# A change to a kernel

A Trainium2 kernel in raw Bass. Each change is traced through the code before it is run; then its result is given, and at the end why.

## The inputs

From the reference program:

~~~python
kernel_name = 'mk_vit_tower_d1_tok_img256_r4_9300f0'
~~~

The reference program's inputs, by name, type and shape:

~~~text
x: float32 [4, 1, 1024, 64]
L0_tok_d_gamma_batched: float32 [1024, 1024]
L0_tok_Wq: float32 [64, 64]
L0_tok_bq: float32 [64]
L0_tok_Wk: float32 [64, 64]
L0_tok_bk: float32 [64]
L0_tok_Wv: float32 [64, 64]
L0_tok_bv: float32 [64]
L0_tok_Wo: float32 [64, 64]
L0_tok_bo: float32 [64]
L0_tok_prelu_a: float32 []
L0_attn_Wx: float32 [64, 128]
L0_attn_bx: float32 [128]
L0_attn_Wbc: float32 [64, 256]
L0_attn_bbc: float32 [256]
L0_attn_Wd: float32 [64, 128]
L0_attn_bd: float32 [128]
L0_attn_Wy: float32 [128, 64]
L0_attn_by: float32 [64]
L0_ffn_gate_w: float32 [64, 16]
L0_ffn_gate_b: float32 [16]
L0_ffn_w1: float32 [16, 64, 128]
L0_ffn_w2: float32 [16, 64, 128]
L0_ffn_w3: float32 [16, 128, 64]
~~~

## The kernel

This version passes the check below. Parts that the changes do not touch are left out, as marked.

~~~python
from contextlib import ExitStack
import concourse.bass as bass
from concourse import mybir
F32 = mybir.dt.float32
BF16 = mybir.dt.bfloat16
I32 = mybir.dt.int32
ALU = mybir.AluOpType
ACT = mybir.ActivationFunctionType
AX_X = mybir.AxisListType.X
PE_ENGINE = mybir.EngineType.PE
SP_ENGINE = mybir.EngineType.SP
P = 128
NB, T, D = 4, 1024, 64
CH = 128
NE, HID = 16, 128
HALVES, UNITS = 2, 4
LAST = UNITS - 1
BH = NB // HALVES
CW = T // 2
JT = T // P
UT = BH * CW // P
TT = UT // BH
STEPS = JT
ALL_STEPS = UNITS * STEPS
# ... lines 25 to 27 left out
GB = 4
PAIRS = GB // 2
# ... lines 30 to 41 left out
ALL_GROUPS = ROUTED + DENSE
ALL_PAIRS = ALL_GROUPS // 2
EPS = 1e-5
LAST_TILES = 4
COMBINES = UT // LAST_TILES
D0, X0, B0, C0, SSMCOLS = 0, 128, 256, 384, 512
# ... lines 48 to 62 stand in the diff
MIX_LAG = 1
MIX_BUFS = 3
# ... lines 65 to 70 stand in the diff
ACT_BUFS = 4
WEIGHTS_AFTER = (-2, -2, -2, -2, -1, 3, 3, 6, 7, 7, 8, 8)
# ... lines 73 to 80 stand in the diff
RES_BUFS = 2
SPLIT = 3
LEAD = 2
DENSE_RUNS = (0, 0, 0, 32)
FIRST_TURN = 18
def items():
    order, e = [], 0
    for r, n in enumerate(DENSE_RUNS):
        order += [("dense", k) for k in range(e, e + n)]
        e += n
        if r < PARTS:
            order += [("routed", g) for g in range(r * GROUPS, (r + 1) * GROUPS)]
    return order
ITEMS = items()
# ... lines 95 to 102 stand in the diff
    units = ROUTED_UNITS if name in ROUTING else (DENSE_UNIT,) if name in DENSE_WORK else range(UNITS)
    return [u for u in units if m - unit_end(u) == BEAT[name][u == LAST]]
def scores_at(m):
    step = m // 2 if m % 4 == 2 else (m + 1) // 2
    return [step] if m % 4 in (2, 3) and 0 < step < ALL_STEPS else []
def pv_at(m):
    step = 2 * (m // 4 - 1) + m % 4
    return [step] if m % 4 < 2 and 0 <= step < ALL_STEPS else []
def piece_at(n):
    return n // PIECES - LEAD, n % PIECES
def expert_pieces_at(m):
    k = m - FFN_BEAT
    if not 0 <= k < len(FFN_RATES):
        return []
    first = sum(FFN_RATES[:k])
    return [piece_at(i) for i in range(first, first + FFN_RATES[k])]
# ... lines 119 to 134 left out
def build_layer(nc, xT, dgT, wqk, vecs, wssm, wgate, rows, wvo, wy, w12, w3, out):
    with ExitStack() as ctx:
        def sb(name, shape, dt=F32):
            return ctx.enter_context(nc.sbuf_tensor(name, shape, dt))
        def sem(name):
            return ctx.enter_context(nc.semaphore(name))
        slots_dram = [nc.dram_tensor(f"slots{r}", [GROUPS * GB * P, D], F32).ap() for r in range(PARTS)]
# ... lines 142 to 145 left out
        v = sb("v", [P, HALVES, JT, BH, D])
        mixed = sb("mixed", [P, MIX_BUFS, BH, CW])
        hT = sb("hT", [P, 2, CW])
        squares = sb("squares", [P, UT, D])
        n1 = sb("n1", [P, UT, D])
        n2 = sb("n2", [P, 2, UT, D])
        nT = sb("nT", [P, CW])
        relu_neg = nT
        stats = sb("stats", [P, 2, 3, UT])
        tnh = sb("tnh", [P, BH, CW])
        keep = sb("keep", [P, BH, CW])
        drive = sb("drive", [P, BH, CW])
        read = tnh
        state = sb("state", [P, BH, 2, CW])
        h = sb("h", [P, UNITS, UT, D])
# ... lines 161 to 167 stand in the diff
        der = sb("der", [P, NDER])
        row = sb("row", [P, NE])
        row_v = sb("row_v", [P, D])
        w12_sb = sb("w12_sb", [P, NE, 2 * HID])
        w12_shared = sb("w12_shared", [P, WEIGHT_BUFS, PAIRS, 2 * HID])
        w3_sb = sb("w3_sb", [P, NE * D])
        wvo_sb = mixed[0:D, 1, 1, 0:VCOLS]
        eps = sb("eps", [P, 1])
# ... lines 176 to 182 stand in the diff
        ones16 = sb("ones16", [P, NE])
        block_at = sb("block_at", [SHARED, NE])
        iota_i = sb("iota_i", [P, NE], I32)
        zeros = sb("zeros", [P, 256])
        logits = sb("logits", [P, UT, NE])
        best = sb("best", [P, 2, UT])
# ... lines 189 to 204 left out
        slots = sb("slots", [P, SLOT_BUFS, 2 * GB, D])
        slots_t = sb("slots_t", [P, 2, 2 * PAIRS, P])
# ... lines 207 to 211 left out
        dispatch = sb("dispatch", [P, 2, UT, NE])
        pick = xs[:, 0, :].bitcast(BF16).rearrange("p (e m) -> p e m", e=NE)
        spare_xs = xs[:, 1, :].bitcast(BF16)
        pieces = spare_xs[:, 0:CW].rearrange("p (t b c) -> p t b c", b=BH, c=D)
# ... lines 216 to 219 left out
        ring = ctx.enter_context(nc.psum_tensor("ring", [P, 4, CW], F32))
        acc = ctx.enter_context(nc.psum_tensor("acc", [P, CW], F32))
        side = ctx.enter_context(nc.psum_tensor("side", [P, 2, CW], F32))
        turn = ctx.enter_context(nc.psum_tensor("turn", [P, CW], F32))
        ld_wqk, ld_vec, ld_wvo, ld_small, ld_w3 = (sem(f"ld_{n}") for n in ("wqk", "vec", "wvo", "small", "w3"))
# ... lines 225 to 229 left out
        consts_pool, consts, der_done = sem("consts_pool"), sem("consts"), sem("der_done")
# ... lines 231 to 233 left out
        scores_done, mixed_done, pv_done = sem("scores_done"), sem("mixed_done"), sem("pv_done")
        relu_done, prelu_done = sem("relu_done"), sem("prelu_done")
        cen_done = [sem("cen1"), sem("cen2")]
        squared = [sem("squared1"), sem("squared2")]
        var_done = [sem("var1"), sem("var2")]
        std_done = [sem("std1"), sem("std2")]
        norm_done = [sem("norm1"), sem("norm2")]
        turned, nT_done = sem("turned"), sem("nT_done")
        d_done, x_done, b_done, c_done = sem("d_done"), sem("x_done"), sem("b_done"), sem("c_done")
# ... lines 243 to 249 stand in the diff
        spread_done, owner_row = sem("spread_done"), sem("owner_row")
        diff_done, half_done = sem("diff_done"), sem("half_done")
        raw_taken, scale_done = sem("raw_taken"), sem("scale_done")
        scattered = [sem(f"scattered{i}") for i in range(PARTS)]
        ld_slots = [sem(f"ld_slots{i}") for i in range(SLOT_BUFS)]
        sturned, sin_done = sem("sturned"), sem("sin_done")
# ... lines 256 to 266 left out
        dve_step = sem("dve_step")
        block = ctx.enter_context(nc.Block())
        def unit_of(u):
            return u // 2, u % 2
        def load_of_dg(th, j):
# ... lines 272 to 278 stand in the diff
        given_bank = side[:, 1, :]
        def spread_bank(e):
            if e % 2 == 1:
                return side[:, 1, :]
# ... lines 283 to 288 stand in the diff
            return turn[0:1, CW - SHARED:CW]
        def own_expert(block):
            return NE - 1 - block
        def hidden_banks(n):
            return ring[:, 2 * (n % 2):2 * (n % 2) + 2, :]
        def tiles(bank):
            return bank.rearrange("p (i d) -> p i d", d=D)
        KQ_ORDER = ("K0", "Q0", "K1", "Q1")
        def kq_bank(hh, name):
            if hh == 0:
                return side[:, 0 if name[0] == "K" else 1, :]
            return {"K0": turn[:, :], "Q0": side[:, 0, :], "K1": side[:, 1, :], "Q1": turn[:, :]}[name]
        def v_bank(hh, c):
            return (turn[:, :], acc[:, :])[c] if hh == 0 else side[:, c, :]
# ... lines 303 to 306 left out
        def _(sp):
            def load_x(hh, c):
                sp.dma_start(xs[:, hh, c * CW:(c + 1) * CW],
                             xT[hh * BH:(hh + 1) * BH, :, c * CW:(c + 1) * CW].rearrange("b d t -> (b d) t")
                             ).then_inc(ld_x[hh][c], 16)
            def load_dg(th, jj):
                sp.dma_start(dg[:, th, 2 * jj:2 * jj + 2, :],
                             dgT[2 * jj * P:(2 * jj + 2) * P, th * CW:(th + 1) * CW]
# ... lines 315 to 322 stand in the diff
                load_dg(0, jj)
            load_x(1, 0)
            load_x(1, 1)
            sp.dma_start(wgate_sb[:, :], wgate).then_inc(ld_small, 16)
            sp.dma_start(wssm_sb[:, :], wssm).then_inc(ld_small, 16)
            sp.dma_start(row[:, :], rows).then_inc(ld_small, 16)
            sp.dma_start(wy_sb[:, :], wy).then_inc(ld_small, 16)
            for jj in range(4):
                load_dg(1, jj)
            sp.wait_ge(consts, 1)
            for r in range(PARTS):
                flat = slots_dram[r].rearrange("(p z c) e -> p z (c e)", p=P, c=256 // D)
                sp.dma_start(flat, zeros[:, :].unsqueeze(1).broadcast_to([P, flat.shape[1], 256])).then_inc(zeroed, 16)
            for r in (0, D):
                sp.dma_start(w12_sb[r:r + D, :, :], w12.rearrange("(e d) c -> d e c", d=D)).then_inc(ld_w12, 16)
            sp.dma_start(w3_sb[:, :], w3).then_inc(ld_w3, 16)
            def load_slots(i):
                r, g = part_and_group(2 * i)
                if g == 0:
                    sp.wait_ge(scattered[r], 16 * 2 * UT)
                if i >= SLOT_BUFS:
                    sp.wait_ge(sturned, i - SLOT_BUFS + 1)
                sp.dma_start(slots[:, i % SLOT_BUFS, :, :],
                             slots_dram[r][g * GB * P:(g + 2) * GB * P, :]
                             .rearrange("(n p) c -> p n c", p=P)).then_inc(ld_slots[i % SLOT_BUFS], 16)
            def load_weights(k):
                r, g = part_and_group(SHARED_AT[k])
                if g == OWN_GROUPS:
                    sp.wait_ge(owner_done, r + 1)
# ... lines 352 to 354 left out
                if k >= WEIGHT_BUFS:
                    sp.wait_ge(hid_done, ROUTED_POS[SHARED_AT[k - WEIGHT_BUFS]] + 1)
                for j in range(GB):
                    sp.dma_start(w12_shared[rows_b(j % 2), k % WEIGHT_BUFS, j // 2, :],
                                 w12[bass.ds(owner[j] * D, D), :]).then_inc(ld_shared[k % WEIGHT_BUFS], 16)
            for k in range(len(SHARED_NO)):
                if WEIGHTS_AFTER[k] < 0:
                    load_weights(k)
            for n in range(ROUTED // 2):
                load_slots(n)
                for k in range(len(SHARED_NO)):
                    if WEIGHTS_AFTER[k] == n:
                        load_weights(k)
            def out_tiles(u, i0, n_tiles, b):
                hh, c = unit_of(u)
                t0, nt = c * TT + i0 // BH, n_tiles // BH
                sp.dma_start(
                    out[hh * BH + b, t0 * P:(t0 + nt) * P, :].rearrange("(t p) d -> p t d", p=P),
                    h[:, u, i0:i0 + n_tiles, :].rearrange("p (t b) d -> p t b d", b=BH)[:, :, b, :]).then_inc(out_done, 16)
            done = 0
            for u, m in OUT_ORDER:
                if u == DENSE_UNIT:
                    sp.wait_ge(summed, m + 1)
                else:
                    done += 1
                    sp.wait_ge(combined, done)
                for b in range(BH):
                    out_tiles(u, m * LAST_TILES, LAST_TILES, b)
            sp.wait_ge(out_done, 16 * BH * len(OUT_ORDER))
        @block.gpsimd
        def _(pool):
            n = [0]
            def link(ins):
                n[0] += 1
                ins.then_inc(consts_pool, 1)
                pool.wait_ge(consts_pool, n[0])
# ... lines 391 to 397 left out
            link(pool.memset(center_m[:, :], 0.0))
            link(pool.memset(center_m[0:D, 0:D], -1.0 / D))
            link(pool.memset(center_m[D:P, D:P], -1.0 / D))
            link(pool.tensor_tensor(center_m[:, :], center_m[:, :], ident[:, :], ALU.add))
# ... lines 402 to 410 left out
            pool.tensor_copy(block_at[:, :], iota_i[0:SHARED, :]).then_inc(consts, 1)
# ... lines 412 to 416 left out
            for b in range(BH):
# ... lines 418 to 423 left out
            def scatter(u):
# ... lines 425 to 428 left out
                for i in range(UT):
                    for k in range(2):
                        pool.indirect_dma_start(
                            out=slots_dram[r], out_offset=bass.IndirectOffsetOnAxis(ap=slot_i[:, r, k, i:i + 1], axis=0),
                            in_=n2[:, u % 2, i, :], in_offset=None).then_inc(scattered[r], 16)
# ... lines 434 to 450 left out
        def _(s):
            def take_kq(hh, name):
# ... lines 453 to 455 left out
                s.activation(kq_part(hh, name), kq_bank(hh, name), ACT.Identity, bias=vec[:, col:col + 1]).then_inc(kq_done, 1)
            def relus(u):
# ... lines 458 to 462 left out
                s.activation(hT[:, u % 2, :], acc[:, :], ACT.Relu, bias=vec[:, BO:BO + 1]).then_inc(relu_done, 1)
                s.activation(relu_neg[:, :], acc[:, :], ACT.Relu, scale=-1.0, bias=der[:, NEG_BO:NEG_BO + 1]).then_inc(relu_done, 1)
            def norm_squares(which, u):
                s.wait_ge(cen_done[which], u + 1)
# ... lines 467 to 470 left out
                if which == 1:
                    s.wait_ge(raw_taken, u + 1)
                rows_ = (turn[:, :], n2[:, u % 2].rearrange("p i d -> p (i d)"))[which]
                if u == LAST:
                    s.activation(squares[:, :, :].rearrange("p i d -> p (i d)"), rows_, ACT.Square).then_inc(squared[which], 1)
                    return
                for i in range(UT):
                    last = s.activation(squares[:, i, :], rows_[:, i * D:(i + 1) * D], ACT.Square, accum_out=stats[:, which, 0, i:i + 1])
                last.then_inc(var_done[which], 1)
            def take_raw(u):
# ... lines 481 to 487 stand in the diff
                             bias=eps[:, 0:1]).then_inc(std_done[which], 1)
            def scale_rows(u):
                s.wait_ge(scale_done, u + 1)
                s.wait_ge(raw_taken, u + 1)
                for i in range(UT):
                    last = s.activation(n2[:, u % 2, i, :], n2[:, u % 2, i, :], ACT.Copy, scale=stats[:, 1, 2, i:i + 1])
                last.then_inc(norm_done[1], 1)
            def load_table(u, n, func):
                s.activation(spare[:, 4 * u + n:4 * u + n + 1], eps[:, :], func)
            def take_turned(u):
                s.wait_ge(turned, u + 1)
                s.activation(nT[:, :], turn[:, :], ACT.Copy).then_inc(nT_done, 1)
            def take_d(u):
# ... lines 501 to 504 left out
                s.activation(tnh[:, :, :], side[:, :, :], ACT.Tanh, scale=0.5, bias=der[:, HALF_BD:HALF_BD + 1]).then_inc(tanh_done, 1)
                s.wait_ge(tanh_done, u + 1)
                s.activation(drive[:, :, :], tnh[:, :, :], ACT.Copy, scale=0.5, bias=0.5).then_inc(sig_done, 1)
            def take_keep(u):
                s.activation(keep[:, :, :], tnh[:, :, :], ACT.Copy, scale=-0.5, bias=0.5).then_inc(keep_done, 1)
            def take_h(u):
                s.wait_ge(h2_done, u + 1)
                s.activation(h[:, u].rearrange("p i d -> p (i d)"), side[:, 1, :], ACT.Copy).then_inc(h_done, 1)
            def take_x(u):
                s.wait_ge(x_turned, 1)
                s.activation(nT2[:, :], x_bank, ACT.Copy).then_inc(nT2_done, 1)
            def take_given():
                s.wait_ge(given_turned, 1)
                s.activation(given_t[:, :], given_bank, ACT.Copy).then_inc(given_done, 1)
            def take_sum(c):
                s.wait_ge(res_done, DENSE_POS[(c + 1) * NE - 1] + 1)
                s.activation(sum_t[:, c, :], sum_bank, ACT.Copy).then_inc(sum_done, 1)
            def half_tanhs(u):
                s.wait_ge(diff_done, u + 1)
                s.activation(half_tanh[:, u], diff[:, u], ACT.Tanh, scale=0.5).then_inc(half_done, 1)
            def take_slots(i):
# ... lines 526 to 532 stand in the diff
                    s.wait_ge(act_done, n - 1)
                s.activation(silu[:, n % 2], hidden_banks(n)[:, :, 0:PAIRS * P], ACT.Silu).then_inc(silu_done, 1)
            def take_result(i):
                s.wait_ge(res_done, ROUTED_POS[2 * i + 1] + 1)
                if i >= RES_BUFS:
                    s.wait_ge(stored[i % RES_BUFS], 16 * (i // RES_BUFS))
                s.activation(res[:, i % RES_BUFS].rearrange("p n d -> p (n d)"), result_bank, ACT.Copy).then_inc(res_read, 1)
# ... lines 540 to 543 left out
            def expert_piece(i, piece):
# ... lines 545 to 548 left out
                if piece == 1 and i == X_PAIR:
                    take_x(DENSE_UNIT)
                if piece == 1 and i == GIVEN_PAIR:
                    take_given()
                if piece == 3:
                    if routed_pair(i - 1) is not None:
# ... lines 555 to 560 stand in the diff
            s.wait_ge(der_done, 1)
            for name in KQ_ORDER:
                take_kq(0, name)
            s.wait_ge(consts, 1)
            for m in range(BEATS):
                if m in PROJ1_BEATS and PROJ1_BEATS[m] != "V":
                    take_kq(1, PROJ1_BEATS[m])
                for u in due("h", m):
                    take_h(u)
                for u in due("sq2", m):
                    take_raw(u)
# ... lines 572 to 580 stand in the diff
                        load_table(u, 1, ACT.Sqrt)
                for u in due("sq1", m):
# ... lines 583 to 588 stand in the diff
                    take_turned(u)
                for u in due("tanh", m):
                    take_d(u)
                for u in due("half", m):
                    half_tanhs(u)
                for u in due("keep", m):
# ... lines 595 to 602 left out
        def _(pe):
            def warm_up(n):
                for i in range(n):
                    pe.matmul(ring[:, 0, 0:P], ones[:, :], ones[:, :], start=True, stop=True)
            def project_kq(hh, name):
                c = int(name[1])
                if hh == 0 and name == "K0":
                    pe.wait_ge(ld_wqk, 16)
                if hh == 0 and c == 1:
                    pe.wait_ge(kq_done, 1 if name == "K1" else 2)
                if hh == 1 and name == "K0":
                    pe.wait_ge(v_done, 1)
                if hh == 1 and name in ("Q0", "K1"):
                    pe.wait_ge(v_done, 4)
                if hh == 1 and name == "Q1":
                    pe.wait_ge(kq_done, 5)
                pe.wait_ge(ld_x[hh][c], 16)
                w0 = 0 if name[0] == "K" else P
                pe.matmul(kq_bank(hh, name), wqk_sb[:, w0:w0 + P], xs[:, hh, c * CW:(c + 1) * CW],
                          start=True, stop=True).then_inc(kq_proj, 1)
            def project_v(hh, c):
                pe.wait_ge(wv_done, 2 if c == 0 else 3)
                if hh == 1:
                    pe.wait_ge(kq_done, 4)
                pe.wait_ge(ld_x[hh][c], 16)
                for j in range(JT // 2):
                    x0 = c * CW + j * P
                    mm = pe.matmul(v_bank(hh, c)[:, j * P:(j + 1) * P], xs[:, hh, x0:x0 + P], wv[:, :], start=True, stop=True)
                mm.then_inc(v_proj, 1)
            def scores(step):
# ... lines 633 to 642 left out
                if step >= 2:
                    pe.wait_ge(mixed_done, step - 1)
                for b in range(BH):
                    mm = pe.matmul(ring[:, 2 * (step % 2) + b, :], kq[rows_b(b), hh, 0, j * P:(j + 1) * P],
                                   kq[rows_b(b), hh, 1, th * CW:(th + 1) * CW], start=True, stop=True)
                mm.then_inc(scores_done, 1)
            def pv(step):
                u, j = divmod(step, STEPS)
                pe.wait_ge(mixed_done, step + 1)
# ... lines 652 to 657 left out
                for b in range(BH):
                    mm = pe.matmul(acc[rows_b(b), :], v[:, u // 2, j, b, :], mixed[:, step % MIX_BUFS, b, :],
                                   start=j == 0, stop=j == JT - 1)
                mm.then_inc(pv_done, 1)
            def center1(u):
# ... lines 663 to 670 left out
                for t in range(TT):
                    mm = pe.matmul(turn[:, t * P:(t + 1) * P], hT[:, u % 2, t * P:(t + 1) * P], center_m[:, :],
                                   start=True, stop=True)
                mm.then_inc(cen_done[0], 1)
            def turn_norm(u):
                pe.wait_ge(norm_done[0], u + 1)
                rows_ = n1[:, :, :].rearrange("p (t b) d -> p t (b d)", b=BH)
                for t in range(TT):
                    mm = pe.transpose(turn[:, t * P:(t + 1) * P], rows_[:, t, :], ident[:, :])
                mm.then_inc(turned, 1)
            def product(col, done):
                for b in range(BH):
                    mm = pe.matmul(side[:, b, :], wssm_sb[rows_b(b), col:col + CH], nT[rows_b(b), :], start=True, stop=True)
                mm.then_inc(done, 1)
            def product_d(u):
# ... lines 686 to 690 left out
                else:
                    pe.wait_ge(logits_done, u)
# ... lines 693 to 703 left out
            def ssm_out(u):
                pe.wait_ge(read_done, u + 1)
                for b in range(BH):
                    mm = pe.matmul(side[rows_b(b), 0, :], wy_sb[:, :], read[:, b, :], start=True, stop=True)
                mm.then_inc(wy_done, 1)
# ... lines 709 to 723 stand in the diff
            def count(u):
                r = part_of(u)
                pe.wait_ge(chosen_done, r + 1)
                pe.wait_ge(nT_done, u + 2)
                if r >= 1:
# ... lines 729 to 736 left out
                for i in range(1, UT + 1):
                    mm = pe.matmul(bank[:, i * NE:n + NE], ones[:, :], picked[:, 0:n + NE - i * NE], start=False, stop=i == UT)
                mm.then_inc(count_done, 1)
            def owner_rows(u):
# ... lines 741 to 744 left out
                    pe.wait_ge(*turn_free[0])
                    turn_free[0] = (owner_done, PARTS)
                pe.matmul(owner_bank(u), owner_col[0:SHARED, :], ident[0:SHARED, 0:SHARED],
                          start=True, stop=True).then_inc(owner_row, 1)
            owner = {}
# ... lines 750 to 761 stand in the diff
                pe.wait_ge(norm_done[1], u + 1)
                pe.wait_ge(logits_done, u + 1)
                rows_ = n2[:, u % 2].rearrange("p (t b) d -> p t (b d)", b=BH)
                for t in range(TT):
                    mm = pe.transpose(x_bank[:, t * P:(t + 1) * P], rows_[:, t, :], ident[:, :])
                mm.then_inc(x_turned, 1)
            def hidden(p, q):
                n = ITEMS[p][1]
                r, g = part_and_group(n)
# ... lines 771 to 776 stand in the diff
                        pe.wait_ge(owner_done, r + 1)
                    _, owner[n] = nc.values_load_multi_w_load_instructions(
                        owner_i[0:1, k * GB:(k + 1) * GB], engines=[PE_ENGINE], min_val=0, max_val=NE - 1,
                        skip_runtime_bounds_check_because="the owner of a block is at most NE - 1")
                    pe.wait_ge(ld_shared[k % WEIGHT_BUFS], 16 * GB * (k // WEIGHT_BUFS + 1))
                pe.wait_ge(sin_done, n // 2 + 1)
                if p >= 2:
                    pe.wait_ge(act_done, p - 1)
                for part in range(2):
                    c = (part * PAIRS + q) * P
                    for b in range(2):
# ... lines 788 to 791 left out
                        mm = pe.matmul(hidden_banks(p)[:, b, c:c + P], w[:, part * HID:(part + 1) * HID],
                                       slots_t[rows_b(b), n // 2 % 2, n % 2 * PAIRS + q, :], start=True, stop=True)
                if q == PAIRS - 1:
                    mm.then_inc(hid_done, 1)
            def result(p):
# ... lines 797 to 804 left out
                for k in range(GB):
                    e = own_expert(g * GB + k) if g < OWN_GROUPS else owner[n][k]
                    w = w3_sb[:, e * D:(e + 1) * D] if g < OWN_GROUPS else w3_sb[:, bass.ds(e * D, D)]
                    mm = pe.matmul(result_bank[:, (n % 2 * GB + k) * D:(n % 2 * GB + k + 1) * D], act[:, p % ACT_BUFS, k % 2, k // 2 * P:(k // 2 + 1) * P],
                                   w, start=True, stop=True)
                mm.then_inc(res_done, 1)
            def turn_given():
# ... lines 812 to 814 left out
                for t in range(TT):
                    mm = pe.matmul(given_bank[:, t * P:(t + 1) * P], pieces[:, t].rearrange("p b c -> p (b c)"), ident_b[:, :],
                                   start=True, stop=True)
                mm.then_inc(given_turned, 1)
            def spread_gate(e):
# ... lines 820 to 823 left out
                if e == NE // 2:
                    pe.wait_ge(sin_done, ROUTED // 2)
                pe.matmul(spread_bank(e), pick[:, e, :], given_t[:, :], start=True, stop=True).then_inc(spread_out, 1)
            def hidden_dense(p):
# ... lines 828 to 831 left out
                cols = slice(c * PAIRS * P, (c + 1) * PAIRS * P)
                for part in range(2):
                    for b in range(BH):
                        x = weighed[rows_b(b), e, cols] if part else nT2[rows_b(b), cols]
                        mm = pe.matmul(hidden_banks(p)[:, b, part * PAIRS * P:(part + 1) * PAIRS * P],
                                       w12_sb[rows_b(b), e, part * HID:(part + 1) * HID], x, start=True, stop=True)
                mm.then_inc(hid_done, 1)
            def result_dense(p):
# ... lines 840 to 845 left out
                for b in range(BH):
                    mm = pe.matmul(sum_bank[rows_b(b), :], w3_sb[:, e * D:(e + 1) * D], act[:, p % ACT_BUFS, b, :],
                                   start=e == 0, stop=e == NE - 1)
                mm.then_inc(res_done, 1)
            def turn_sum(c):
# ... lines 851 to 853 left out
                for t in range(PAIRS):
                    mm = pe.transpose(turned_sum(c)[:, t * P:(t + 1) * P], sum_t[:, c, t * P:(t + 1) * P], ident[:, :])
                mm.then_inc(sum_turned, 1)
            def expert_piece(i, piece):
# ... lines 858 to 872 left out
                        (result if ITEMS[p][0] == "routed" else result_dense)(p)
                if piece == 3:
                    if routed_pair(i + 2) is not None:
                        turn_slots(routed_pair(i + 2))
                    if i in TURN_AT:
# ... lines 878 to 898 stand in the diff
                    if PROJ1_BEATS[m] == "V":
                        project_v(1, 0)
                        project_v(1, 1)
                    else:
                        project_kq(1, PROJ1_BEATS[m])
                if m == GATE_W_BEAT:
                    pe.wait_ge(ld_small, 64)
                    pe.wait_ge(kq_done, 6)
                    pe.matmul(side[:, 0, 0:2 * NE], center_m[:, :], wgate_sb[:, :], start=True, stop=True).then_inc(cg_done, 1)
                for u in due("count", m):
                    count(u)
                for u in due("owner_row", m):
                    owner_rows(u)
                for u in due("center2", m):
                    center2(u)
                for u in due("turn_h", m):
                    turn_h(u)
# ... lines 916 to 934 left out
        def _(dve):
            steps = [0]
            def link(ins):
                steps[0] += 1
                ins.then_inc(dve_step, 1)
                dve.wait_ge(dve_step, steps[0])
            def row_of(r, n):
                return r[:, :].unsqueeze(1).broadcast_to([P, n, r.shape[1]])
            def take_v(hh, c):
                dve.wait_ge(v_proj, 2 * hh + c + 1)
                dve.tensor_tensor(v[:, hh, c * JT // 2:(c + 1) * JT // 2].rearrange("p j b d -> p (j b) d"),
                                  tiles(v_bank(hh, c)), row_of(row_v, JT), ALU.add).then_inc(v_done, 1)
            def mix(step):
# ... lines 948 to 954 left out
                dve.tensor_tensor(mixed[:, step % MIX_BUFS], ring[:, r:r + 2, :],
                                  dg[:, u % 2, j, :].unsqueeze(1).broadcast_to([P, BH, CW]), ALU.mult).then_inc(mixed_done, 1)
            def prelu(u):
                dve.wait_ge(relu_done, 2 * u + 2)
                dve.scalar_tensor_tensor(out=hT[:, u % 2, :], in0=relu_neg[:, :], scalar=der[:, NEG_A:NEG_A + 1],
                                         in1=hT[:, u % 2, :], op0=ALU.mult, op1=ALU.add).then_inc(prelu_done, 1)
            def norm_var(which, u):
                dve.wait_ge(squared[which], 1)
                dve.tensor_reduce(stats[:, which, 0, :], squares[:, :, :], AX_X, ALU.add).then_inc(var_done[which], 1)
            def norm_scale(which, u):
                dve.wait_ge(std_done[which], u + 1)
                if which == 1:
                    if u >= 1:
                        dve.wait_ge(norm_done[1], u)
                    dve.reciprocal(stats[:, 1, 2, :], stats[:, 1, 1, :]).then_inc(scale_done, 1)
                    if u == LAST:
                        dve.wait_ge(scale_done, u + 1)
                        dve.wait_ge(raw_taken, u + 1)
                        dve.tensor_tensor(n2[:, u % 2], n2[:, u % 2], stats[:, 1, 2, :].unsqueeze(2).broadcast_to([P, UT, D]),
                                          ALU.mult).then_inc(norm_done[1], 1)
                    return
                link(dve.reciprocal(stats[:, 0, 2, :], stats[:, 0, 1, :]))
                if u >= 1:
                    dve.wait_ge(turned, u)
                dve.tensor_tensor(n1[:, :, :], tiles(turn[:, :]), stats[:, 0, 2, :].unsqueeze(2).broadcast_to([P, UT, D]),
                                  ALU.mult).then_inc(norm_done[0], 1)
            def ssm_xs(u):
                dve.wait_ge(x_done, u + 1)
                dve.wait_ge(sig_done, u + 1)
                dve.scalar_tensor_tensor(out=drive[:, :, :], in0=side[:, :, :], scalar=vec[:, BX:BX + 1], in1=drive[:, :, :],
                                         op0=ALU.add, op1=ALU.mult).then_inc(xs_done, 1)
            def ssm_bx(u):
                dve.wait_ge(b_done, u + 1)
                dve.wait_ge(xs_done, u + 1)
                dve.scalar_tensor_tensor(out=drive[:, :, :], in0=side[:, :, :], scalar=vec[:, BB:BB + 1], in1=drive[:, :, :],
                                         op0=ALU.add, op1=ALU.mult).then_inc(bx_done, 1)
            def ssm_scan(u, b):
# ... lines 992 to 996 left out
                dve.tensor_tensor_scan(state[:, b, u % 2, :], keep[:, b, :], drive[:, b, :], start,
                                       ALU.mult, ALU.add).then_inc(scan_done, 1)
            def ssm_read(u):
                dve.wait_ge(c_done, u + 1)
                dve.wait_ge(scan_done, 2 * u + 2)
                dve.scalar_tensor_tensor(out=read[:, :, :], in0=side[:, :, :], scalar=vec[:, BC:BC + 1],
                                         in1=state[:, :, u % 2, :], op0=ALU.add, op1=ALU.mult).then_inc(read_done, 1)
            def residual(u):
                dve.wait_ge(wy_done, u + 1)
# ... lines 1006 to 1015 stand in the diff
                if k == 0:
                    dve.wait_ge(logits_done, u + 1)
                link(dve.tensor_reduce(best[:, k], logits[:, :, :], AX_X, ALU.max))
                link(dve.tensor_tensor(mark[:, :, :], logits[:, :, :], best[:, k].unsqueeze(2).broadcast_to(full), ALU.is_equal))
                link(dve.tensor_tensor(mark[:, :, :], mark[:, :, :], rank_of[:, :].unsqueeze(1).broadcast_to(full), ALU.mult))
            def choose_one(u, k):
                link(dve.tensor_reduce(r_b[:, k], mark[:, :, :], AX_X, ALU.max))
                link(dve.tensor_tensor(top[:, k], mark[:, :, :], r_b[:, k].unsqueeze(2).broadcast_to(full), ALU.is_equal))
                if k == 0:
                    link(dve.scalar_tensor_tensor(out=logits[:, :, :], in0=top[:, 0], scalar=-3e38, in1=logits[:, :, :],
                                                  op0=ALU.mult, op1=ALU.add))
# ... lines 1027 to 1032 left out
            def place(u):
# ... lines 1034 to 1038 left out
                link(dve.tensor_tensor_scan(first_slot[:, 1:NE], ones16[:, 1:NE], n_int[:, 0:NE - 1], 0.0, ALU.mult, ALU.add))
                link(dve.scalar_tensor_tensor(out=slot[:, :, :], in0=ranks, scalar=float(P),
                                              in1=first_slot[:, :].unsqueeze(1).broadcast_to(full), op0=ALU.is_ge, op1=ALU.mult))
                dve.scalar_tensor_tensor(out=slot[:, :, :], in0=ranks, scalar=-float(P), in1=slot[:, :, :],
                                         op0=ALU.add, op1=ALU.add).then_inc(count_read, 1)
            def give_slots(u):
                r = part_of(u)
                dve.wait_ge(count_read, r + 1)
                link(dve.tensor_tensor(found[:, :, :, :], top[:, :, :, :],
                                       slot[:, :, :].unsqueeze(1).broadcast_to([P, 2, UT, NE]), ALU.mult))
                link(dve.tensor_reduce(slot_f[:, :, :], found[:, :, :, :], AX_X, ALU.add))
                dve.scalar_tensor_tensor(out=slot_i[:, r], in0=r_b[:, :, :], scalar=float(P), in1=slot_f[:, :, :],
                                         op0=ALU.mult, op1=ALU.add).then_inc(slot_done, 1)
            def spread(u):
                r = part_of(u)
                link(dve.tensor_tensor(is_past[:, :], first_slot[0:SHARED, :], block_at[:, :], ALU.is_le))
                if r >= 1:
                    dve.wait_ge(owner_row, r)
                dve.tensor_reduce(owner_col[:, :], is_past[:, :], AX_X, ALU.add).then_inc(spread_done, 1)
            def owners(u):
                r = part_of(u)
                dve.wait_ge(owner_row, r + 1)
# ... lines 1061 to 1063 left out
            def weights(u):
                dve.wait_ge(half_done, u + 1)
                for k in range(2):
                    link(dve.tensor_scalar(weight[:, u, :, k], half_tanh[:, u], 0.5 - k, 0.5, ALU.mult, ALU.add))
            def gated(n):
# ... lines 1069 to 1071 left out
                dve.tensor_tensor(act[:, n % ACT_BUFS], hidden_banks(n)[:, :, PAIRS * P:2 * PAIRS * P], silu[:, n % 2],
                                  ALU.mult).then_inc(act_done, 1)
            def dispatches(u):
                for k in range(2):
                    link(dve.tensor_tensor(dispatch[:, k], top[:, k], weight[:, u, :, k].unsqueeze(2).broadcast_to(full), ALU.mult))
                link(dve.tensor_tensor(dispatch[:, 0], dispatch[:, 0], dispatch[:, 1], ALU.add))
                dve.wait_ge(pieces_zeroed, 1)
                rest, left = (dispatch[:, k].rearrange("p (t b) e -> p t b e", b=BH) for k in range(2))
# ... lines 1080 to 1084 left out
            def weigh(e):
                dve.wait_ge(spread_out, e + 1)
                dve.wait_ge(mixed_done, ALL_STEPS)
                dve.wait_ge(nT2_done, 1)
                dve.tensor_tensor(weighed[:, e, :], spread_bank(e), nT2[:, :], ALU.mult).then_inc(weighed_done, 1)
            def add_sum(c):
                i = slice(c * GB, (c + 1) * GB)
# ... lines 1092 to 1105 left out
            def combine(r, m):
                u = ROUTED_UNITS[r]
                i = slice(m * LAST_TILES, (m + 1) * LAST_TILES)
# ... lines 1109 to 1111 left out
                link(dve.tensor_tensor(got, got, weight[:, u, i, :].unsqueeze(3).broadcast_to([P, LAST_TILES, 2, D]), ALU.mult))
                link(dve.tensor_tensor(h[:, u, i], h[:, u, i], got[:, :, 0, :], ALU.add))
                dve.tensor_tensor(h[:, u, i], h[:, u, i], got[:, :, 1, :], ALU.add).then_inc(combined, 1)
            dve.wait_ge(ld_vec, 16)
            link(dve.tensor_scalar(der[:, NEG_A:NEG_BO + 1], vec[:, PRELU:BO + 1], -1.0, None, ALU.mult))
            dve.tensor_scalar(der[:, HALF_BD:HALF_BD + 1], vec[:, BD:BD + 1], 0.5, None, ALU.mult).then_inc(der_done, 1)
            dve.wait_ge(der_done, 1)
            dve.wait_ge(wvo_done, 1)
            dve.wait_ge(consts_pool, 3)
            dve.tensor_copy(wv[0:D, 0:D], acc[0:D, 0:D]).then_inc(wv_done, 1)
            dve.tensor_copy(wv[D:P, D:P], acc[D:P, 0:D]).then_inc(wv_done, 1)
# ... lines 1123 to 1133 stand in the diff
                if m == GATE_W_BEAT:
                    dve.wait_ge(cg_done, 1)
                    dve.tensor_copy(gate_w[:, :], side[:, 0, 0:2 * NE]).then_inc(gate_w_done, 1)
                for u in due("place", m):
                    place(u)
                for u in due("slots", m):
                    give_slots(u)
                for u in due("spread", m):
                    spread(u)
                for u in due("owners", m):
                    owners(u)
                for u in due("weights", m):
                    weights(u)
                for u in due("dispatch", m):
                    dispatches(u)
                if LAST in due("var2", m):
                    norm_var(1, LAST)
                for u in due("scale2", m):
                    norm_scale(1, u)
                for u in due("logits", m):
# ... lines 1154 to 1159 left out
                for u in due("prelu", m):
                    prelu(u)
                if LAST in due("var1", m):
                    norm_var(0, LAST)
# ... lines 1164 to 1169 left out
                for b in range(BH):
# ... lines 1171 to 1180 left out
def kernel(**inputs):
# ... lines 1182 to 1195 left out
    vecs = np.stack([both(a("L0_tok_bk")), both(a("L0_tok_bq")), a("L0_attn_bx"), bbc[:n], bbc[n:], a("L0_attn_bd"),
                     np.broadcast_to(a("L0_tok_prelu_a"), (P,)), both(a("L0_tok_bo")), both(a("L0_attn_by"))], axis=1)
    wv_t = a("L0_tok_Wv").T
    wvo = np.concatenate([wv_t, wv_t, np.broadcast_to(a("L0_tok_bv")[:, None], (D, P)), a("L0_tok_Wo")], axis=1)
    w12 = np.concatenate([a("L0_ffn_w1"), a("L0_ffn_w2")], axis=2).reshape(NE * D, 2 * HID)
    arrays = {
        "xT": a("x").reshape(NB, T, D).transpose(0, 2, 1),
        "dgT": a("L0_tok_d_gamma_batched").T,
        "wqk": wqk, "vecs": vecs, "wssm": wssm, "wgate": diagonal(a("L0_ffn_gate_w")),
        "rows": np.broadcast_to(a("L0_ffn_gate_b"), (P, NE)),
        "wvo": wvo, "wy": a("L0_attn_Wy"), "w12": w12,
# ... lines 1207 to 1215 left out
~~~

## The check

Each version is built for the chip and then run in the instruction-level simulator with its race detector on. The run must end, and the outputs must be finite and agree with the reference within bounds. A version can fail by a data race, a semaphore race, a deadlock, NaN or inf, wrong values, a read of memory that it has not written, or a refusal by the build. The simulator fills memory that was never written with NaN and refuses most reads of bytes that still belong to an earlier tile.

## Change 1, to the kernel above

~~~diff
--- before.py
+++ after.py
@@ -48,15 +48,16 @@
 BK, BQ, BX, BB, BC, BD, PRELU, BO, BY, NVEC = 0, 1, 2, 3, 4, 5, 6, 7, 8, 9
 NEG_A, NEG_BO, HALF_BD, NDER = 0, 1, 2, 3
 VW, VB, VO, VCOLS = 0, 128, 256, 320
+CG = P + 2 * NE
 BEAT = {
     "relu": (1, 1), "sq1": (2, 2), "std1": (2, 4), "tanh_table": (6, 4), "turned": (4, 4), "tanh": (14, 6),
     "keep": (15, 11), "half": (21, 21), "sqrt_table": (14, 15), "sq2": (18, 18), "std2": (18, 18), "h": (20, 21),
     "center1": (2, 2), "turn": (5, 6), "d": (7, 7), "x": (8, 8), "b": (10, 12), "c": (12, 14), "out": (15, 16),
-    "center2": (16, 17), "turn_h": (21, 17), "count": (24, 21), "owner_row": (27, 14), "prelu": (0, 0),
+    "center2": (16, 17), "turn_h": (21, 19), "count": (24, 21), "owner_row": (28, 14), "prelu": (0, 0),
     "var1": (0, 3), "scale1": (5, 4), "xs": (9, 10), "bx": (11, 12), "scan0": (12, 14), "scan1": (12, 15),
     "read": (13, 15), "residual": (14, 15), "var2": (17, 18), "scale2": (18, 18), "rows2": (18, 1),
-    "logits": (19, 18), "mark0": (19, 19), "one0": (22, 19), "mark1": (22, 20), "one1": (22, 21), "place": (25, 24),
-    "slots": (25, 24), "spread": (25, 27), "owners": (30, 35), "weights": (24, 22), "dispatch": (4, 22),
+    "logits": (19, 18), "mark0": (19, 19), "one0": (22, 19), "mark1": (22, 20), "one1": (22, 21), "place": (26, 24),
+    "slots": (26, 24), "spread": (26, 27), "owners": (31, 35), "weights": (24, 22), "dispatch": (4, 22),
 }
 ROUTING = ("count", "owner_row", "place", "slots", "spread", "owners")
 DENSE_WORK = ("dispatch",)
@@ -65,6 +66,7 @@
 PV_LAG = 3
 UB = 2 * STEPS
 BEATS = UNITS * UB - 2 + PV_LAG + max(last for _, last in BEAT.values()) + 1
+FIRST_PROJ_BEAT = 2
 PROJ1_BEATS = {5: "V", 7: "K0", 8: "Q0", 9: "K1", 10: "Q1"}
 GATE_W_BEAT = 12
 SLOT_BUFS = 2
@@ -73,8 +75,8 @@
 GIVEN_PAIR = 6
 FIRST_SPREAD = 8
 X_PAIR = 4
-FFN_BEAT = 65
-FFN_RATES = (1, 2, 1, 2, 1, 1, 0, 1, 0, 1, 1, 1, 2, 0, 1, 1, 1, 1, 2, 4, 0, 3, 0, 1)
+FFN_BEAT = 62
+FFN_RATES = (4, 4, 0, 1, 1, 0, 2, 1, 1, 0, 2, 0, 1, 0, 1, 0, 0, 0, 1, 2, 1, 2, 4, 0, 3, 0, 1)
 POOL_ORDER = ("s0", "s1", "s2", "g0", "g1", "g2")
 PIECES = 4
 WEIGHT_BUFS = 8
@@ -95,8 +97,7 @@
 ROUTED_POS = [ITEMS.index(("routed", g)) for g in range(ROUTED)]
 DENSE_POS = [ITEMS.index(("dense", k)) for k in range(DENSE)]
 COMBINE_AFTER = (11, 13, 15, 17, 21, 24)
-WARM = 50
-WARM2 = 20
+WARM = 30
 def unit_end(u):
     return UB * (u + 1) - 2 + PV_LAG
 def due(name, m):
@@ -161,7 +162,8 @@
         wqk_sb = sb("wqk_sb", [P, 2 * P])
         wssm_sb = sb("wssm_sb", [P, SSMCOLS])
         wgate_sb = sb("wgate_sb", [P, 2 * NE])
-        gate_w = sb("gate_w", [P, 2 * NE])
+        cg = sb("cg", [P, CG])
+        center_m, gate_w = cg[:, 0:P], cg[:, P:CG]
         wv = sb("wv", [P, P])
         wy_sb = sb("wy_sb", [P, D])
         vec = sb("vec", [P, NVEC])
@@ -176,7 +178,6 @@
         ones_f = sb("ones_f", [P, 1])
         spare = sb("spare", [P, 4 * UNITS])
         ident = sb("ident", [P, P])
-        center_m = sb("center_m", [P, P])
         before = sb("before", [P, P], BF16)
         ones = sb("ones", [P, P], BF16)
         rank_of = sb("rank_of", [P, NE])
@@ -243,7 +244,7 @@
         tanh_done, sig_done, keep_done = sem("tanh_done"), sem("sig_done"), sem("keep_done")
         xs_done, bx_done, scan_done, read_done = sem("xs_done"), sem("bx_done"), sem("scan_done"), sem("read_done")
         wy_done, hT2_done = sem("wy_done"), sem("hT2_done")
-        raw_done, logits_done = sem("raw_done"), sem("logits_done")
+        logits_done = sem("logits_done")
         h2_done, h_done = sem("h2_done"), sem("h_done")
         chosen_done, count_done, count_read = sem("chosen_done"), sem("count_done"), sem("count_read")
         slot_done, owner_done = sem("slot_done"), sem("owner_done")
@@ -272,7 +273,8 @@
             return ld_dg[4 * th + j // 2]
         def rows_b(b):
             return slice(b * D, (b + 1) * D)
-        slots_bank = acc[:, :]
+        def slots_bank(i):
+            return ring[:, i, :] if i < 2 else acc[:, :]
         result_bank = turn[:, :]
         sum_bank = side[:, 0, 0:CW // 2]
         x_bank = side[:, 0, :]
@@ -283,6 +285,8 @@
             return side[:, 0, :] if e < NE // 2 else acc[:, :]
         def turned_sum(c):
             return side[:, 1, 0:GB * D]
+        def cg_tiles():
+            return side[:, :, 0:2 * CG].rearrange("p k (t c) -> p k t c", c=CG)
         def count_bank(u):
             return turn[:, 0:(UT + 1) * NE]
         def owner_bank(u):
@@ -315,8 +319,6 @@
                              .rearrange("(a p) t -> p a t", p=P)).then_inc(ld_dg[4 * th + jj], 16)
             sp.dma_start(wqk_sb[:, :], wqk).then_inc(ld_wqk, 16)
             load_x(0, 0)
-            sp.dma_start(wvo_sb, wvo).then_inc(ld_wvo, 16)
-            sp.dma_start(vec[:, :], vecs).then_inc(ld_vec, 16)
             load_dg(0, 0)
             load_x(0, 1)
             for jj in range(1, 4):
@@ -481,7 +483,8 @@
                 s.wait_ge(cen_done[1], u + 1)
                 if u >= 2:
                     s.wait_ge(scattered[part_of(u - 2)], 16 * 2 * UT)
-                s.activation(n2[:, u % 2].rearrange("p i d -> p (i d)"), side[:, 1, :], ACT.Copy).then_inc(raw_taken, 1)
+                s.activation(n2[:, u % 2].rearrange("p (k t b) d -> p k t (b d)", k=2, b=BH), cg_tiles()[:, :, :, 0:P],
+                             ACT.Copy).then_inc(raw_taken, 1)
             def norm_std(which, u):
                 s.wait_ge(var_done[which], u + 1)
                 s.activation(stats[:, which, 1, :], stats[:, which, 0, :], ACT.Sqrt, scale=1.0 / D,
@@ -526,7 +529,7 @@
                 s.wait_ge(sturned, i + 1)
                 if i >= 2:
                     s.wait_ge(hid_done, ROUTED_POS[2 * (i - 2) + 1] + 1)
-                s.activation(slots_t[:, i % 2].rearrange("p n c -> p (n c)"), slots_bank, ACT.Copy).then_inc(sin_done, 1)
+                s.activation(slots_t[:, i % 2].rearrange("p n c -> p (n c)"), slots_bank(i), ACT.Copy).then_inc(sin_done, 1)
             def silus(n):
                 s.wait_ge(hid_done, n + 1)
                 if n >= 2:
@@ -555,6 +558,8 @@
                         take_result(routed_pair(i - 1))
                     if i in END_AT:
                         take_sum(END_AT.index(i))
+            s.dma_start(vec[:, :], vecs).then_inc(ld_vec, 16)
+            s.dma_start(wvo_sb, wvo).then_inc(ld_wvo, 16)
             s.wait_ge(consts_pool, 1)
             s.activation(spare[:, 0:1], ones_f[:, :], ACT.Tanh)
             s.wait_ge(ld_vec, 16)
@@ -572,9 +577,6 @@
                     norm_squares(1, u)
                 for u in due("std2", m):
                     norm_std(1, u)
-                for u in due("rows2", m):
-                    if u < LAST:
-                        scale_rows(u)
                 for u in due("relu", m):
                     relus(u)
                     if u == 0:
@@ -583,6 +585,9 @@
                     norm_squares(0, u)
                 for u in due("std1", m):
                     norm_std(0, u)
+                for u in due("rows2", m):
+                    if u < LAST:
+                        scale_rows(u)
                 for u in due("tanh_table", m):
                     load_table(u, 2, ACT.Tanh)
                 for u in due("turned", m):
@@ -709,15 +714,12 @@
             def center2(u):
                 pe.wait_ge(hT2_done, u + 1)
                 for t in range(TT):
-                    mm = pe.matmul(side[:, 1, t * P:(t + 1) * P], hT[:, u % 2, t * P:(t + 1) * P], center_m[:, :],
+                    mm = pe.matmul(side[:, t // 2, t % 2 * CG:(t % 2 + 1) * CG], hT[:, u % 2, t * P:(t + 1) * P], cg[:, :],
                                    start=True, stop=True)
                 mm.then_inc(cen_done[1], 1)
-                for t in range(TT):
-                    mm = pe.matmul(side[:, 0, t * 2 * NE:(t + 1) * 2 * NE], hT[:, u % 2, t * P:(t + 1) * P], gate_w[:, :],
-                                   start=True, stop=True)
-                mm.then_inc(raw_done, 1)
             def turn_h(u):
                 pe.wait_ge(raw_taken, u + 1)
+                pe.wait_ge(logits_done, u + 1)
                 for t in range(TT):
                     mm = pe.transpose(side[:, 1, t * P:(t + 1) * P], hT[:, u % 2, t * P:(t + 1) * P], ident[:, :])
                 mm.then_inc(h2_done, 1)
@@ -750,12 +752,14 @@
             turn_free = [(nT_done, UNITS)]
             def turn_slots(i):
                 if i == 0:
+                    pe.wait_ge(mixed_done, ALL_STEPS - 1)
+                if i == 2:
                     pe.wait_ge(relu_done, 2 * UNITS)
                 pe.wait_ge(ld_slots[i % SLOT_BUFS], 16 * (i // SLOT_BUFS + 1))
-                if i >= 1:
+                if i >= 3:
                     pe.wait_ge(sin_done, i)
                 for q in range(2 * PAIRS):
-                    mm = pe.transpose(slots_bank[:, q * P:(q + 1) * P],
+                    mm = pe.transpose(slots_bank(i)[:, q * P:(q + 1) * P],
                                       slots[:, i % SLOT_BUFS, 2 * q:2 * q + 2, :].rearrange("p n d -> p (n d)"), ident[:, :])
                 mm.then_inc(sturned, 1)
             def turn_x(u):
@@ -771,6 +775,8 @@
                 k = SHARED_NO.get(n)
                 if n == 0 and q == 0:
                     pe.wait_ge(ld_w12, 32)
+                    pe.wait_ge(sin_done, 2)
+                if n == 1 and q == 0:
                     pe.wait_ge(mixed_done, ALL_STEPS)
                 if g >= OWN_GROUPS and q == 0:
                     if g == OWN_GROUPS:
@@ -878,21 +884,21 @@
                         turn_sum(TURN_AT.index(i))
             pe.wait_ge(consts_pool, 2)
             warm_up(WARM)
+            project_kq(0, "K0")
             pe.wait_ge(ld_wvo, 16)
             pe.matmul(acc[:, 0:D], wvo_sb[:, VW:VW + P], wvo_sb[:, VO:VO + D], start=True, stop=True)
             pe.matmul(acc[:, D:2 * D], wvo_sb[:, VB:VB + P], wvo_sb[:, VO:VO + D], start=True, stop=True).then_inc(wvo_done, 1)
-            warm_up(WARM2)
-            project_kq(0, "K0")
             project_kq(0, "Q0")
             project_v(0, 0)
             scores(0)
-            project_v(0, 1)
-            project_kq(0, "K1")
-            project_kq(0, "Q1")
-            pe.wait_ge(consts, 1)
             for m in range(BEATS):
                 for step in scores_at(m):
                     scores(step)
+                if m == FIRST_PROJ_BEAT:
+                    project_v(0, 1)
+                    project_kq(0, "K1")
+                    project_kq(0, "Q1")
+                    pe.wait_ge(consts, 1)
                 for step in pv_at(m):
                     pv(step)
                 if m in PROJ1_BEATS:
@@ -1006,10 +1012,13 @@
                 dve.scalar_tensor_tensor(out=hT[:, u % 2, :], in0=side[:, 0, :], scalar=vec[:, BY:BY + 1], in1=hT[:, u % 2, :],
                                          op0=ALU.add, op1=ALU.add).then_inc(hT2_done, 1)
             def take_logits(u):
-                dve.wait_ge(raw_done, u + 1)
+                dve.wait_ge(cen_done[1], u + 1)
                 dve.wait_ge(scale_done, u + 1)
-                raw = side[:, 0, 0:UT * NE].rearrange("p (i e) -> p i e", e=NE)
-                link(dve.tensor_tensor(logits[:, :, :], raw, stats[:, 1, 2, :].unsqueeze(2).broadcast_to([P, UT, NE]), ALU.mult))
+                for k in range(2):
+                    i = slice(k * UT // 2, (k + 1) * UT // 2)
+                    raw = cg_tiles()[:, k, :, P:CG].rearrange("p t (b e) -> p t b e", b=BH)
+                    scale = stats[:, 1, 2, i].rearrange("p (t b) -> p t b", b=BH).unsqueeze(3).broadcast_to([P, UT // 4, BH, NE])
+                    link(dve.tensor_tensor(logits[:, i, :].rearrange("p (t b) e -> p t b e", b=BH), raw, scale, ALU.mult))
                 dve.tensor_tensor(logits[:, :, :], logits[:, :, :], row_of(row, UT), ALU.add).then_inc(logits_done, 1)
             full = [P, UT, NE]
             def choose_marks(u, k):
@@ -1123,11 +1132,12 @@
             dve.tensor_copy(row_v[:, :], acc[:, D:2 * D]).then_inc(wv_done, 1)
             dve.wait_ge(wv_done, 3)
             take_v(0, 0)
-            take_v(0, 1)
             dve.wait_ge(consts, 1)
             for m in range(BEATS):
                 if m >= MIX_LAG and (m - MIX_LAG) % 2 == 0 and m - MIX_LAG < 2 * ALL_STEPS:
                     mix((m - MIX_LAG) // 2)
+                if m == FIRST_PROJ_BEAT:
+                    take_v(0, 1)
                 if m in PROJ1_BEATS and PROJ1_BEATS[m] == "V":
                     take_v(1, 0)
                     take_v(1, 1)
~~~

### Trace

1. Diff in order.
- `CG` = 128+32 = 160.
- BEAT: LAST's turn_h 17→19; owner_row 27→28; place, slots and spread 25→26; owners 30→31.
- `FIRST_PROJ_BEAT`=2.
- FFN_BEAT 65→62, with new FFN_RATES.
- WARM is 30 and WARM2 is gone.
- center_m and gate_w become slices of `cg`.
- raw_done is removed.
- slots_bank(i) is ring 0, ring 1, then acc; cg_tiles is new.
- The vec and wvo loads move from the SP queue to the ACT queue.
- take_raw and take_slots read the new places.
- rows2 moves after std1 on ACT.
- center2 is one matmul per tile; turn_h gains a logits_done wait.
- turn_slots and hidden have new waits.
- The first projections are reordered on PE, and take_v(0,1) moves on DVE.
- take_logits reads both side banks.

2. center2 shapes. UT=8, TT=4. Tile t goes to bank t//2, columns t%2*160 to +160: tile 0 is bank 0 at 0:160, tile 3 is bank 1 at 160:320. Each output is 640 bytes inside one 2 KiB bank. cg_tiles is [P,2,2,160]. take_raw takes 0:128 into n2 viewed as [P,2,2,128], with i = (k,t,b), which matches. Each `raw` half is [P,2,2,16] against four scale values viewed as (t,b). Shapes and order agree.

3. Is there a bank conflict between take_raw on ACT and take_logits on DVE? The Trainium skill's PSUM page makes two engines on one bank and quadrant an error even for two reads. take_logits waits `scale_done`, which follows std_done, var_done, the squares and raw_taken. The reads are ordered. turn_h writes bank 1 and now waits `logits_done, u + 1` besides raw_taken, so it cannot overwrite the gate columns. product_d of the next unit waits logits_done. center2 waits hT2_done, which residual increments after reading bank 0; bank 1 was last read by ssm_read, which precedes ssm_out.

4. Who writes cg before it is read? Pool writes columns 0:128 with memset and add; center1 already used these after consts. DVE writes 128:160 at beat 12, waiting cg_done. The first center2 is at 17+16=33, after residual(0) on DVE, which is later in that engine's order than the copy. The bytes are written first.

5. Start-up. PE now issues K0, the wvo products, Q0, V(0,0) and scores(0); V(0,1), K1 and Q1 come at beat 2, after scores(1). ACT waits for K1 and Q1 before its loop. PE reaches beat 2 without needing mixed_done (steps 0 and 1 do not wait). Bank acc for V(0,1) was read by the wv copies, and `wv_done` 3 guards it. DVE takes V(0,1) at beat 2 after mix(0) at beat 1, and the first pv comes at m=4. scores(2) at m=3 waits mixed_done 1, already issued. vec and wvo are still awaited through ld_vec and ld_wvo. No cycle appears here.

6. rows2 after std1. At unit u's beat 18 (next unit's beat 2), norm_squares(0,u+1) and norm_std(0,u+1) now precede scale_rows(u). They need center1 and ACT's own squares, not n2. That closes.

7. Ring reuse. scores(30) uses banks 0,1 and scores(31) banks 2,3. turn_slots(0) waits mixed_done 31, so mix(30) has read banks 0,1; turn_slots(1) follows on PE. hidden(0) writes banks 0,1 after sin_done 2; hidden(1) writes 2,3 after mixed_done 32. turn_slots(2) takes acc after relu_done 8, and turn_slots(3) waits sin_done 3. The data order is sound. ACT's placement of take_slots(1) against silus(0) is left out.

8. How early is turn_slots(0)? FFN_BEAT=62 and the first rate is 4, so pieces n=0..3 fall in beat 62. piece_at(3) = (-2, 3), and `if piece == 3` issues turn_slots(0) at PE beat 62. Formerly the rates 1,2,1 put n=3 at beat 67. It waits `ld_slots[0]` ≥ 16. What must SP do before load_slots(0)?

9. SP first runs every `load_weights(k)` with `WEIGHTS_AFTER[k] < 0`: k=0..4, since entry 4 is -1. Own blocks are 16 (`NE - 1 - block`), so OWN_GROUPS is 4. The defining lines are left out, but twelve entries over three parts (DENSE_RUNS has four runs) give four shared groups a part. So k=4 is the first shared group of part 1: g == OWN_GROUPS, r=1, and SP executes `sp.wait_ge(owner_done, 2)` before load_slots(0). Routed units are 0,1,2: count waits nT_done u+2, which unit 3 could never meet, so part 1 is unit 1.

10. When does owner_done reach 2? owners(1) is on DVE at unit_end(1)+31 = 33+31 = beat 64 (its increment lies in left-out lines; the name and waits point there). Its owner_row comes from PE at 33+28=61, before the block. Does DVE reach 64? unit_end(2)=49, so residual(2) is at 49+14 = DVE beat 63, with `dve.wait_ge(wy_done, u + 1)` = 3. ssm_out(2), which increments wy_done, is at "out" 15: PE beat 64.

11. Closing the ring of waits:
- PE at beat 62 sits in turn_slots(0) on ld_slots[0].
- SP sits on owner_done ≥ 2 before load_slots(0).
- DVE cannot pass beat 63, `residual(2)` on wy_done ≥ 3, ahead of owners(1) in beat 64.
- PE would give wy_done 3 only in beat 64.

Could the load be issued elsewhere? ld_slots is incremented only in load_slots, on SP's queue, after those weights. Could owners come before residual? Not at 31: DVE beat 63 wholly precedes beat 64. At the earlier value 30 owners(1) stood in beat 63, and turn_slots(0) at 67 came after ssm_out(2), so the passing kernel had no such ring.

12. Remaining places: LAST's turn_h at beat 84 waits logits at 83 on DVE, and take_h is at 86; no inversion. turn_given's waits are left out.

13. Weighing: the PSUM and SBUF accesses of the merged center2 and of the ring slots are ordered. The early FFN start with the later owners beat makes PE, SP and DVE wait on one another, on every schedule, given four shared groups per part. The forecast is a hang near beat 62, before any output is compared. The doubt is in the left-out constants and in where PE issues its pieces.

Verdict before the run: it deadlocks (chance of passing: 17 in 100).

### Result

The version deadlocked.

~~~text
DeadlockException: Deadlock detected!
simulate(): machine quiescent with 43 timeline(s) still parked — deadlock:
  core 0 I-1099: parked on SemWait { wait: SyncWait { sync_type: semaphore, id: 187, ant_name: Some("sturned"), wait_mode: sem_ge_imm, wait_value: Some(1), wait_reg: None }, receive_overhead_ns: 8 }
  core 0 I-1848: parked on SemWait { wait: SyncWait { sync_type: semaphore, id: 185, ant_name: Some("ld_slots0"), wait_mode: sem_ge_imm, wait_value: Some(16), wait_reg: None }, receive_overhead_ns: 29 }
[cut]
~~~

## Trying a fix

Steps 8 to 11 found this fault. I-1848's `ld_slots0` ≥ 16 is the wait in `turn_slots(0)`; I-1099's `sturned` ≥ 1 is likely the ACT wait behind it. The list is cut before any SP wait. Entry 4 of `WEIGHTS_AFTER` must move past the first two slot loads; 3 joins entries 5 and 6.

~~~diff
--- before.py
+++ after.py
@@ -72,5 +72,5 @@
 SLOT_BUFS = 2
 ACT_BUFS = 4
-WEIGHTS_AFTER = (-2, -2, -2, -2, -1, 3, 3, 6, 7, 7, 8, 8)
+WEIGHTS_AFTER = (-2, -2, -2, -2, 3, 3, 3, 6, 7, 7, 8, 8)
 GIVEN_PAIR = 6
 FIRST_SPREAD = 8
~~~

SP now needs only `owner_done` 1 and the scatter of part 0 before `load_slots(0)` and `load_slots(1)`, so PE can leave beats 62 and 63 and give `wy_done` 3 in beat 64. The wait for `owner_done` 2 then follows `load_slots(3)`, still before the weights of part 1 are needed. Buffers and counts stay the same. The remaining risk is the left-out order of `take_slots` against `silus` on ACT, or a race in the new ring slots that the hang hid. Chance of passing: 77 in 100.

The patched version passed the check.

The run confirms that moving entry 4 lets the program end; it was not run on a chip. The patch cures the ring. It gives up an early issue: the DMAs of `load_weights(4)` now stand behind `load_slots(3)`, so behind `sturned` 2. By the printed beats, 1 would also do. "SP now needs only `owner_done` 1 and the scatter of part 0" is false: SP also waits `consts` 1.

## Why change 1 failed

The rule is the code's: each queue stands at its wait, so SP issues no slots load while an earlier entry's wait is unmet, and here that wait hung, through DVE, on work that PE had yet to issue. Before the change, `turn_slots(0)` at PE beat 67 stood behind `ssm_out(2)` at 64. The Trainium skill's page on debugging hangs names unsatisfiable semaphore waits as a cause, so a chip would hang too (not run).

The trace in hindsight. The forecast was right. Steps 8 to 11 decided it: beat 62 for `turn_slots(0)`, `owner_done` 2 on SP, beats 63 and 64 on DVE and PE.

Step 6 is false for u=2: "norm_squares(0,u+1) and norm_std(0,u+1) now precede scale_rows(u)". LAST has std1 at 65+4 = 69, while `scale_rows(2)` is at 49+18 = 67; there only the squares come first. The ring does not depend on it.

Step 9 inferred four shared groups a part, and step 10 the increment of `owner_done`, from left-out lines; the pass after moving entry 4 alone agrees with both. On the simulator that pass also settles step 7's doubt about `take_slots(1)`, as the patched version leaves ACT's order alone.

To carry over. When a consumer's beat is moved earlier, or the beat of work that its loading queue waits for is moved later, follow that queue back to its first wait and check that no earlier entry on it waits, directly or through another engine, for work that the consumer's own engine issues later.
